# A change to a kernel

A Trainium2 kernel in raw Bass. Each change is traced through the code before it is run; then its result is given, and at the end why.

## The inputs

The reference program's inputs, by name, type and shape:

~~~text
x: float32 [4, 256, 256]
fside_BxS2xS2_0: float32 [4, 256, 256]
ctx_1024: float32 [4, 256, 128]
L0_attn_Wq: float32 [256, 256]
L0_attn_Wk: float32 [256, 256]
L0_attn_Wv: float32 [256, 256]
L0_attn_Wo: float32 [256, 256]
L0_ffn_w_gate: float32 [256, 1024]
L0_ffn_w_up: float32 [256, 1024]
L0_ffn_w_down: float32 [1024, 256]
L1_attn_norm_w: float32 [256]
L1_attn_W_skip: float32 [512, 256]
L1_attn_W_in: float32 [512, 256]
L1_attn_conv_w: float32 [512, 1, 4]
L1_attn_conv_b: float32 [512]
L1_attn_W_d1: float32 [128, 512]
L1_attn_W_d2: float32 [512, 128]
L1_attn_b_d2: float32 [512]
L1_attn_W_Bm: float32 [16, 512]
L1_attn_W_Cm: float32 [16, 512]
L1_attn_A_log: float32 [512, 16]
L1_attn_W_D: float32 [512]
L1_attn_W_out: float32 [256, 512]
L1_xattn_Wq: float32 [128, 128]
L1_xattn_bq: float32 [128]
L1_xattn_Wk: float32 [128, 128]
L1_xattn_bk: float32 [128]
L1_ffn_router_weight: float32 [32, 256]
L1_ffn_w_gate: float32 [32, 256, 96]
L1_ffn_w_up: float32 [32, 256, 96]
L1_ffn_w_down: float32 [32, 96, 256]
L1_ffn_sw_gate: float32 [256, 512]
L1_ffn_sw_up: float32 [256, 512]
L1_ffn_sw_down: float32 [512, 256]
L1_ffn_sgate_w: float32 [256, 1]
~~~

## The kernel

This version passes the check below. Parts that the changes do not touch are left out, as marked.

~~~python
from contextlib import ExitStack, contextmanager
import numpy as np
import concourse.bass as bass
from concourse import mybir
F32 = mybir.dt.float32
BF16 = mybir.dt.bfloat16
F32R = mybir.dt.float32r
ALU = mybir.AluOpType
ACT = mybir.ActivationFunctionType
AX = mybir.AxisListType
P = 128
B, S, D = 4, 256, 256
# ... lines 13 to 19 left out
EI, NS, R, KC = 512, 16, 128, 4
KE = EI // P
# ... lines 22 to 24 left out
HALF = T // 2
# ... lines 26 to 32 left out
NQ = 4
# ... lines 34 to 42 left out
    def credit(self, eng, passes=1):
        eng.sem_inc(self.sem, passes * self.per)
    def now(self, eng, i, k, lane=0):
        eng.wait_ge(self.sem, (i + 1) * self.per + lane * self.steps + k + 1)
    def before(self, eng, i, k, lane=0):
# ... lines 48 to 52 left out
def buffers(ctx, nc):
    def sb(name, shape, dt=F32):
        return ctx.enter_context(nc.sbuf_tensor(name, shape, dt))
    def ps(name, banks=1):
        return ctx.enter_context(nc.psum_tensor(name, [P, 512 * banks], F32))
# ... lines 58 to 72 left out
class Norm:
    def __init__(self, ctx, nc):
# ... lines 75 to 84 left out
        self.half = sb("plus_half", [P, B * TT])
# ... lines 86 to 109 left out
    def scaled(self, eng, r, b):
        eng.wait_ge(self.rstd_ready, r * B + b + 1)
        for t in range(TT * b, TT * (b + 1)):
            eng.tensor_scalar(self.XN[:, b, t % TT, :], self.X[:, b, t % TT, :],
                              self.mv[:, t, 0:1], self.rstd[:, t:t + 1],
                              ALU.subtract, ALU.mult).then_inc(self.xn_ready, 1)
    def vector(self, eng, r, beside=None):
# ... lines 117 to 122 left out
    def rstd_of(self, eng, r, b):
        at = slice(TT * b, TT * (b + 1))
# ... lines 125 to 128 left out
    def gpsimd(self, eng, r, whole=False):
# ... lines 130 to 146 left out
    def tensor(self, eng, r, banks, src=None, ready=None, per=1):
# ... lines 148 to 160 left out
    def scalar(self, eng, r, banks, scale=None, after=None):
# ... lines 162 to 173 left out
def split_product(eng, out, terms, start=True, stop=True):
# ... lines 175 to 178 left out
class SplitX:
# ... lines 180 to 183 left out
    def half(self, k, i):
        return tuple(x[:, k, i * HALF:(i + 1) * HALF] for x in (self.high, self.low))
    def scalar(self, eng, r, b):
        if b % 2:
            at = slice((b - 1) * S, (b + 1) * S)
# ... lines 189 to 194 left out
    def low_of(self, eng, b, bank=None):
        eng.wait_ge(self.high_ready, b + 1)
        at = slice(b * S, (b + 1) * S)
        whole = self.nm.xnT[:, :, at] if bank is None else bank[:, :].rearrange("p (k t) -> p k t", k=KD)
        eng.tensor_tensor(self.low[:, :, at], whole, self.high[:, :, at].bitcast(F32), ALU.subtract).then_inc(self.low_ready, 1)
    def vector(self, eng):
        for i in range(2):
            at = slice(i * HALF, (i + 1) * HALF)
# ... lines 203 to 219 left out
def load_weights(eng, w, dram):
    for name, (tile, sem) in w.items():
        eng.dma_start(tile[(slice(None),) * len(tile.shape)], dram[name]).then_inc(sem, 16)
def attention(nc, nm, w, split, dram, diag):
    with ExitStack() as ctx:
# ... lines 225 to 259 left out
        def widen_low(eng, name):
            high, low = wide[name]
            for k in range(KD):
                eng.wait_ge(w_high[name], k + 1)
                if name == "wq":
                    for r in range(2):
                        op = eng.scalar_tensor_tensor(twice(low, k)[:, :, r, :], once(name, k)[:, :, r, :], HD ** -0.5,
                                                      twice(high, k)[:, :, r, :].bitcast(F32), ALU.mult, ALU.subtract)
# ... lines 268 to 289 left out
        def _(eng):
            nm.sems.clear_stale(eng)
            eng.memset(nm.mhalf[:, :], -0.5).then_inc(nm.consts, 1)
            eng.memset(nm.half[:, :], 0.5).then_inc(nm.consts, 1)
# ... lines 294 to 322 left out
        def _(eng):
            def project(b, n):
                name, bank = ("wq", "wk")[n % 2], bank_of(b, n)
                for a in range(2):
                    at = slice((n // 2 * 2 + a) * P, (n // 2 * 2 + a + 1) * P)
# ... lines 328 to 337 left out
            def scores(step, pair):
# ... lines 339 to 342 left out
                for h in range(TT):
                    for part in (KH, KL):
                        for a in range(2):
                            at = slice(32 * (2 * pair + a), 32 * (2 * pair + a + 1))
# ... lines 347 to 358 left out
            def scoresT(step, pair):
# ... lines 360 to 363 left out
                for c in range(TT):
                    for n in range(3):
                        for a in range(2):
                            at = slice(32 * (2 * pair + a), 32 * (2 * pair + a + 1))
# ... lines 368 to 483 left out
        def _(eng):
# ... lines 485 to 488 left out
            def parts(b, n):
                i = 4 * b + n
                eng.wait_ge(high_r, i + 1)
                at = slice(n // 2 * 2, n // 2 * 2 + 2)
                bank = bank_of(b, n)[:, :].rearrange("p (a t) -> p a t", a=2)
                if n % 2 == 0:
                    tile = Q[:, b % 2, at, :]
                    eng.scalar_tensor_tensor(tile, tile.bitcast(F32), masks[:, 0:1], bank, ALU.mult, ALU.add).then_inc(part_r, 1)
# ... lines 497 to 507 left out
            def normalise(step):
# ... lines 509 to 517 left out
                for h in range(TT):
                    op = eng.tensor_tensor(
                        normed(b)[:, h, g * GH * HD:(g + 1) * GH * HD].rearrange("p (j c) -> p j c", j=GH),
                        view[:, h, :, 0:HD], rden[:, h, :, None].to_broadcast((P, GH, HD)), ALU.mult)
# ... lines 522 to 528 left out
            def weight_amax(b):
# ... lines 530 to 532 left out
                for at, channels in ((slice(0, 2), w["fsT"][0][:, b, :, :]), (slice(2, 3), w["ctxT"][0][:, b, :])):
# ... lines 534 to 577 left out
        def _(eng):
# ... lines 579 to 582 left out
            def keep_xnT(b, bank):
# ... lines 584 to 587 left out
                at = slice(b * S, (b + 1) * S)
# ... lines 589 to 658 left out
def quantised(nc, nm, w, dram):
    with ExitStack() as ctx:
# ... lines 661 to 695 left out
        def _(eng):
            nm.gpsimd(eng, 1)
            for l in lanes:
                rt_r.of(eng, l, 0)
                eng.tensor_tensor(root[:, l, :], ratio[:, l, :], nm.half[:, 0:2], ALU.pow).then_inc(root_r.sem, 1)
            for l in lanes:
                rt2_r.of(eng, l, 0)
                eng.tensor_tensor(root2[:, l, :], ratio2[:, l, :], nm.half[:, 0:1], ALU.pow).then_inc(root2_r.sem, 1)
# ... lines 704 to 812 left out
        def _(eng):
# ... lines 814 to 821 left out
            for l in lanes:
                amf_r.of(eng, l, 0)
                eng.tensor_tensor(ratio[:, l, :], amf[:, l, :], nm.recip_w[:, l, 0:2], ALU.mult).then_inc(rt_r.sem, 1)
# ... lines 825 to 829 left out
            for l in lanes:
# ... lines 831 to 835 left out
                eng.tensor_scalar(sc[:, l, :], ra[:, l, :], EPS_Q, 1.0 / QMAX, ALU.max, ALU.mult).then_inc(sc_r.sem, 1)
# ... lines 837 to 841 left out
            for l in lanes:
                xs_r.of(eng, l, 0)
                gu_r.of(eng, l, 0)
                eng.scalar_tensor_tensor(gd[:, l, :], K[l][1][:, 0:S], sc[:, l, 2:3], XS[:, l, :],
                                         ALU.mult, ALU.mult).then_inc(gd_r.sem, 1)
                eng.scalar_tensor_tensor(ud[:, l, :], K[l][1][:, S:2 * S], sc[:, l, 3:4], XS[:, l, :],
                                         ALU.mult, ALU.mult).then_inc(ud_r.sem, 1)
            for l in lanes:
                sg_r.of(eng, l, 0)
                ud_r.of(eng, l, 0)
                eng.tensor_tensor(aa[:, l, :], sg[:, l, :], ud[:, l, :], ALU.mult).then_inc(aa_r.sem, 1)
# ... lines 853 to 857 left out
                eng.tensor_tensor(ratio2[:, l, :], amf2[:, l, :], nm.recip_w[:, l, 2:3], ALU.mult).then_inc(rt2_r.sem, 1)
# ... lines 859 to 863 left out
            for l in lanes:
# ... lines 865 to 868 left out
                eng.tensor_scalar(sc2[:, l, :], ra2[:, l, :], EPS_Q, 1.0 / QMAX, ALU.max, ALU.mult).then_inc(sc2_r.sem, 1)
# ... lines 870 to 875 left out
            for l in lanes:
                yy_r.of(eng, l, 0)
                ws_r.of(eng, l, 0)
                for h in range(TT):
                    eng.scalar_tensor_tensor(yd[:, l, h, :], K[l][1][:, h * D:(h + 1) * D], sc2[:, l, h:h + 1], WS[:, l, :],
                                             ALU.mult, ALU.mult).then_inc(y_r.sem, 1)
# ... lines 882 to 885 left out
def sparse(nc, nm, w, dram):
    with ExitStack() as ctx:
# ... lines 888 to 890 left out
        C = sb("s_wins", [P, 6, HALF], BF16)
# ... lines 892 to 896 left out
        NB = 3
        GP, UP = [ps(f"s_gate{n}") for n in range(NB)], [ps(f"s_up{n}") for n in range(NB)]
        OUT = [ps(f"s_out{n}") for n in range(2)]
        NT, STEPS = HALF // P, 4
        g_ps, u_ps, sg_r, ab_r, h_r, c_r, w1_r, w2_r, hs_r, hh_r, hl_r, o_ps, x_added = (
            nm.sems.new(f"s_{n}") for n in ("gate_ps", "up_ps", "silu_r", "abs_r", "h_r", "wins_r", "sums1_r", "sums2_r",
# ... lines 903 to 916 left out
        def _(eng):
            nm.tensor(eng, 2, OUT)
            def gates(q, j):
                u, at = 4 * q + j, (4 * (q % 2) + j) * P
                if u >= NB:
                    eng.wait_ge(sg_r, u - NB + 1)
                    eng.wait_ge(h_r, u - NB + 1)
                for bank, name, c in ((GP[u % NB], "f_gate", g_ps), (UP[u % NB], "f_up", u_ps)):
                    split_product(eng, bank[:, :], [
                        (w[name + "_high"][:, k, at:at + P], w[name + "_low"][:, k, at:at + P],
                         *x.half(k, q // 2)) for k in range(KD)]).then_inc(c, 1)
            def downs(q):
                for j in range(4):
# ... lines 930 to 935 left out
                    for t in range(NT):
                        rows = slice(t * P, (t + 1) * P)
# ... lines 938 to 949 left out
        def _(eng):
# ... lines 951 to 957 left out
            for q in range(STEPS):
                for j in range(4):
                    u = 4 * q + j
                    eng.wait_ge(g_ps, u + 1)
                    if u >= 2:
                        eng.wait_ge(h_r, u - 1)
                    eng.activation(SG[:, u % 2, :], GP[u % NB][:, :], ACT.Silu).then_inc(sg_r, 1)
                    if q and j == 0:
                        highs(q - 1)
                    eng.wait_ge(h_r, u + 1)
# ... lines 968 to 972 left out
        def _(eng):
            nm.vector(eng, 2)
            x.vector(eng)
            def wins(q, a, b, n):
# ... lines 977 to 979 left out
                eng.tensor_tensor(C[:, n, :], A[:, a, :], A[:, b, :], ALU.is_ge).then_inc(c_r, 1)
# ... lines 981 to 990 left out
            for q in range(STEPS):
                for j in range(4):
# ... lines 993 to 997 left out
                    eng.tensor_tensor(H[:, j, :], SG[:, u % 2, :], UP[u % NB][:, :], ALU.mult).then_inc(h_r, 1)
# ... lines 999 to 1003 left out
                for j, (a, b) in enumerate(((0, 2), (5, 3), (2, 5), (4, 3))):
                    eng.tensor_tensor(W1[:, j, :], C[:, a, :], C[:, b, :], ALU.add).then_inc(w1_r, 1)
                for j, (a, b, op) in enumerate(((W1[:, 0, :], C[:, 4, :], ALU.add), (W1[:, 1, :], C[:, 0, :], ALU.subtract),
                                                (C[:, 1, :], W1[:, 2, :], ALU.subtract), (W1[:, 3, :], C[:, 1, :], ALU.add))):
                    eng.wait_ge(w1_r, 4 * q + j + 1)
                    eng.tensor_tensor(W2[:, j, :], a, b, op).then_inc(w2_r, 1)
                for j, (least, op) in enumerate(((2.0, ALU.is_ge), (1.0, ALU.is_ge), (0.0, ALU.is_ge), (1.0, ALU.is_le))):
# ... lines 1011 to 1013 left out
                    eng.scalar_tensor_tensor(HS[:, j, :], W2[:, j, :], least, H[:, j, :], op, ALU.mult).then_inc(hs_r, 1)
# ... lines 1015 to 1017 left out
def scan_inputs(nc, nm, w, dram, keep):
    with ExitStack() as ctx:
# ... lines 1020 to 1024 left out
        room = keep.M[:, 1, :, :, :].rearrange("p q k f -> p (q k f)").rearrange("p (a b k e) -> p a b k e", a=2, b=2, k=KD)
# ... lines 1026 to 1053 left out
        def half(t, e, i):
# ... lines 1055 to 1058 left out
        def _(eng):
            for i in range(2):
                bc_r.now(eng, i, 0)
                at = slice(i * HALF, (i + 1) * HALF)
                eng.dma_start(keep.c_dram[:, at], bc[NS:2 * NS, at]).then_inc(bc_out, 16)
                eng.wait_ge(bc_out, 16 * (i + 1))
                if i == 0:
                    for m in range(2):
                        keep.load_c(eng, m)
                    eng.wait_ge(keep.diag.zeroed, 16 * 2 * B)
                bt_r.now(eng, i, 1)
                for b in range(2 * i, 2 * i + 2):
                    keep.diag.write(eng, b, keep.bT)
                if i == 0:
                    eng.wait_ge(keep.diag.written, 16 * 4)
                    keep.load_m(eng, 0)
                    sk_ps.now(eng, 1, 3)
                    keep.load_m(eng, 1)
        @block.gpsimd
        def _(eng):
# ... lines 1079 to 1081 left out
            eng.tensor_tensor(sq[:, :], nm.rstd[:, :], nm.rstd[:, :], ALU.mult).then_inc(ms_ready, 1)
            eng.wait_ge(ms_ready, 1)
            eng.tensor_tensor(ss[:, :], sq[:, :], nm.mv[:, :, 1], ALU.mult).then_inc(ms_ready, 1)
# ... lines 1085 to 1093 left out
        def _(eng):
# ... lines 1095 to 1100 left out
            with eng.Fori(0, 2) as i:
                eng.wait_ge(x.low_ready, i + 1)
                for e in range(KE):
                    for bank, name, out_c, used in ((IN[e % 2], "m_in", in_ps, cin_r), (SK[e % 2], "m_skip", sk_ps, gt_r)):
                        (used.now(eng, i, e - 2) if e >= 2 else used.before(eng, i, e + 2))
                        cols = slice(e * P, (e + 1) * P)
                        split_product(eng, bank[:, :], [
                            (w_high[name][:, k, cols], w_low[name][:, k, cols], half(x.high, k, i), half(x.low, k, i))
                            for k in range(KD)]).then_inc(out_c.sem, 1)
            with eng.Fori(0, 2) as i:
                d1_r.before(eng, i, 0)
                for e in range(KE):
                    x2_r.now(eng, i, e)
                    mm = eng.matmul(D1[:, :], w["m_d1"][0][:, e, :], half(keep.x2, e, i), start=(e == 0), stop=(e == KE - 1))
                mm.then_inc(d1_ps.sem, 1)
                bt_r.before(eng, i, 1)
                for e in range(KE):
                    with fresh_addresses(nc):
                        mm = eng.matmul(BC[0:2 * NS, :], w["m_bc"][0][:, e, :], half(keep.x2, e, i), start=(e == 0),
# ... lines 1120 to 1139 left out
        def _(eng):
# ... lines 1141 to 1146 left out
            eng.activation(keep.A[:, :], a_log, ACT.Exp).then_inc(a_ready, 1)
            for e in range(KE):
                eng.activation(keep.skip[:, e, :], nm.ident[:, :], ACT.Copy, scale=w_d[:, e:e + 1])
            nm.scalar(eng, 3, D2, norm_w, after=x.scalar)
            nm.load_table(eng, ACT.Silu)
            with eng.Fori(0, 2) as i:
                for e in range(KE):
# ... lines 1154 to 1158 left out
                    eng.activation(half(keep.gate, e, i), SK[e % 2][:, :], ACT.Silu).then_inc(gt_r.sem, 1)
                    if e:
                        cv_r.now(eng, i, e - 1)
                        eng.activation(half(keep.x2, e - 1, i), cv[:, (e - 1) % 2, :, :].rearrange("p b t -> p (b t)"),
                                       ACT.Silu, bias=conv_b[:, e - 1:e]).then_inc(x2_r.sem, 1)
                cv_r.now(eng, i, KE - 1)
                eng.activation(half(keep.x2, KE - 1, i), cv[:, (KE - 1) % 2, :, :].rearrange("p b t -> p (b t)"),
                               ACT.Silu, bias=conv_b[:, KE - 1:KE]).then_inc(x2_r.sem, 1)
            with eng.Fori(0, 2) as i:
# ... lines 1168 to 1188 left out
                for n in range(2):
                    turned = BC[:, n * NBLK * NS:(n + 1) * NBLK * NS].rearrange("p (k q n) -> p q k n", k=NBLK, q=NQ)
                    with fresh_addresses(nc):
                        eng.activation(keep.bT[:, bass.ds(2 * i + n, 1), :, :, :].rearrange("p a q k n -> p (a q) k n"), turned,
                                       ACT.Copy).then_inc(bt_r.sem, 1)
        @block.vector
        def _(eng):
# ... lines 1196 to 1204 left out
            for t in range(NT):
                eng.wait_ge(nm.xn_ready, 3 * NT + t + 1)
                eng.tensor_scalar(XR[:, t // TT, t % TT, :], nm.XN[:, t // TT, t % TT, :], rms[:, t:t + 1], None,
                                  ALU.mult).then_inc(xr_ready, 1)
            low_weights(1, "m_skip")
            x.vector(eng)
            eng.wait_ge(padded, 1)
            eng.wait_ge(a_ready, 1)
            eng.tensor_scalar(keep.A[:, :], keep.A[:, :], -1.0, None, ALU.mult).then_inc(a_ready, 1)
            def relu_z(i, e):
                d2_ps.now(eng, i, e)
                az_r.now(eng, i, e)
                eng.tensor_scalar(half(keep.delta, e, i), D2[e % 2][:, :], b_d2[:, e:e + 1], 0.0, ALU.add, ALU.max)\
                   .then_inc(rz_r.sem, 1)
            def delta(i, e):
                lz_r.now(eng, i, e)
                rz_r.now(eng, i, e)
                eng.tensor_tensor(half(keep.delta, e, i), half(keep.delta, e, i), lz[:, e % 2, :], ALU.add).then_inc(dl_r.sem, 1)
            with eng.Fori(0, 2) as i:
                for e in range(KE):
                    cin_r.now(eng, i, e)
                    (x2_r.now(eng, i, e - 2) if e >= 2 else x2_r.before(eng, i, e + 2))
                    eng.tensor_scalar(cv[:, e % 2, :, :], cin[:, e % 2, :, 0:S], conv_w[:, e * KC:e * KC + 1], None,
                                      ALU.mult).then_inc(tap_r.sem, 1)
                    for q in range(1, KC):
                        tap_r.now(eng, i, 3 * e + q - 1)
                        eng.scalar_tensor_tensor(cv[:, e % 2, :, :], cin[:, e % 2, :, q:q + S],
                                                 conv_w[:, e * KC + q:e * KC + q + 1], cv[:, e % 2, :, :],
                                                 ALU.mult, ALU.add).then_inc((cv_r if q == KC - 1 else tap_r).sem, 1)
            with eng.Fori(0, 2) as i:
                bh_r.now(eng, i, 0)
                with fresh_addresses(nc):
                    eng.tensor_tensor(b_parts[:, :, 1, :], b_rows(i), b_parts[:, :, 0, :].bitcast(F32),
                                      ALU.subtract).then_inc(bl_r.sem, 1)
                for e in range(KE):
                    relu_z(i, e)
                for e in range(KE):
                    delta(i, e)
class Diagonals:
    def __init__(self, nc):
        self.dram = nc.dram_tensor("diag_scratch", (B, 2, TB * (ROW + NS // NQ)), F32, kind="Internal").ap()
        self.zeroed = nc.alloc_semaphore("m_diag_zeroed")
        self.written = nc.alloc_semaphore("m_diag_written")
    def region(self, b, g):
        return self.dram[b:b + 1, g:g + 1, :].rearrange("a c f -> (a c f)")
    def zero(self, eng, zeros):
        for b in range(B):
            for g in range(2):
                eng.dma_start(self.region(b, g).rearrange("(t f) -> t f", t=TB),
                              zeros.to_broadcast((TB, ROW + NS // NQ))).then_inc(self.zeroed, 16)
    def write(self, eng, b, bT):
        n = NS // NQ
        for g in range(2):
            places = self.region(b, g).rearrange("(t f) -> t f", t=TB)[:, 0:ROW].rearrange("t (c s) -> t c s", c=NQ * NBLK)
            eng.dma_start(places[:, :, 0:n], bT[g * TB:(g + 1) * TB, b, :, :, :].rearrange("p q k n -> p (q k) n"))\
               .then_inc(self.written, 16)
class Keep:
    def __init__(self, ctx, nc, w, diag):
        self.diag = diag
        sb, _ = buffers(ctx, nc)
        self.x2, self.gate = sb("m_x2T", [P, KE, T]), sb("m_gateT", [P, KE, T])
        self.delta = sb("m_deltaT", [P, KE, T])
        self.A = sb("m_A", [P, KE * NS])
        self.skip = sb("m_skip_diag", [P, KE, P])
        n = NS // NQ
        rows = sb("m_C", [P, 2, 2, n, S])
        third = w["m_wide"][0][:, :, :, :].rearrange("p a k e -> p (a k e)").rearrange("p (q n t) -> p q n t", q=2, n=n)
        self.C = [rows[:, 0, :, :, :], rows[:, 1, :, :, :], third]
        self.bT = sb("m_bT", [P, B, NQ, NBLK, n])
        self.c_in = [nc.alloc_semaphore(f"m_c_in{i}") for i in range(3)]
        self.M = sb("m_b_diag", [P, 2, NQ, NBLK, TB * n], F32R)
        self.m_in = [nc.alloc_semaphore(f"m_diag_in{i}") for i in range(2)]
        self.c_dram = nc.dram_tensor("c_scratch", (NS, T), F32, kind="Internal").ap()
    def load_c(self, eng, m):
        n, b, half = NS // NQ, m // 2, m % 2
        rows = self.c_dram[2 * half * n:2 * (half + 1) * n, b * S:(b + 1) * S].rearrange("(q n) t -> q n t", q=2)
        eng.dma_start(self.C[m % 3], rows[None, :, :, :].to_broadcast((P, 2, n, S))).then_inc(self.c_in[m % 3], 16)
    def load_m(self, eng, b):
        for g in range(2):
            rows = self.diag.region(b, g)[0:TB * ROW].rearrange("(t f) -> t f", f=ROW)
            eng.dma_start(self.M[g * TB:(g + 1) * TB, b % 2, :, :, :].rearrange("p q k f -> p (q k f)").bitcast(F32), rows)\
               .then_inc(self.m_in[b % 2], 16)
def scan(nc, nm, w, dram, keep):
    with ExitStack() as ctx:
# ... lines 1289 to 1295 stand in the diff
        ST = sb("m_dxT", [P, KE, NBLK, 2, P], F32R)
        room = nm.XN[:, :, :, :].rearrange("p b h f -> p (b h f)")
        dx = room[:, 0:2 * S].rearrange("p (r t) -> p r t", r=2)
        twice = room[:, 2 * S:6 * S].rearrange("p (r k g t) -> p r k g t", r=2, k=NBLK, g=2)
        yT = nm.xnT[:, :, :].rearrange("p r (e t) -> p r e t", e=KE)
        U = [ps(f"m_u{n}", 2) for n in range(2)]
        YA, YB, TP = [ps(f"m_y{n}") for n in range(2)], ps("m_y_crossed"), ps("m_dxT_ps")
        y_crossed = sb("m_y_crossed_sb", [P, 2, S])
        swap = sb("m_swap", [P, P])
        Y, O = ([bank[:, n * S:(n + 1) * S] for bank in YA] for n in range(2))
        LAST_O = [U[0][:, n * 2 * S:n * 2 * S + S] for n in range(TT)]
        sem = lambda n: nm.sems.new(n)
        dec_r, u_r, h_r, p_r, y_r = (sem(f"m_{n}_r") for n in ("decay", "u", "h", "p", "y"))
        dx_r, twice_r, high_r, low_r, tp_r = (sem(f"m_{n}") for n in ("dx_r", "dx_twice", "dxT_high", "dxT_low", "dxT_ps_r"))
        yT_r, o_r, x_r = (sem(f"m_{n}") for n in ("yT_r", "o_r", "x_r"))
        part_r, whole_r, swapped = (sem(f"m_{n}") for n in ("y_part_r", "y_whole_r", "y_swap_r"))
        block = ctx.enter_context(nc.Block())
        def at(k):
            return k // (KE * NQ), k // NQ % KE, k % NQ
        @block.sync
        def _(eng):
            keep.load_c(eng, 2)
            eng.wait_ge(keep.diag.written, 16 * 2 * B)
            for m in range(3, 2 * B):
                b, half = (m - 3) // 2, (m - 3) % 2
# ... lines 1321 to 1327 stand in the diff
            def repeat(p):
                eng.wait_ge(dx_r, p + 1)
                if p >= 2:
                    eng.wait_ge(tp_r, p - 1)
                eng.activation(twice[:, p % 2, :, :, :],
                               dx[:, p % 2, :].rearrange("p (k t) -> p k t", t=TB)[:, :, None, :].to_broadcast((P, NBLK, 2, TB)),
                               ACT.Copy).then_inc(twice_r, 1)
            def high(p):
                eng.wait_ge(tp_r, p + 1)
                if p >= KE:
                    eng.wait_ge(u_r, NQ * (p - KE) + NQ)
                eng.activation(ST[:, p % KE, :, 0, :], TP[:, :].rearrange("p (k e) -> p k e", k=NBLK), ACT.Copy).then_inc(high_r, 1)
            def decays(k):
                b, e, q = at(k)
                if k >= ND:
                    eng.wait_ge(h_r, k - ND + 1)
                for n in range(NN):
                    s = e * NS + q * NN + n
                    a = eng.activation(dec[:, k % ND, n, :], keep.delta[:, e, b * S:(b + 1) * S], ACT.Exp, scale=keep.A[:, s:s + 1])
                a.then_inc(dec_r, 1)
            def parts(slot):
                eng.wait_ge(y_r, NQ * slot + NQ)
                if slot >= 2:
                    eng.wait_ge(whole_r, slot - 1)
                eng.activation(y_crossed[:, slot % 2, :], YB[:, 0:S], ACT.Copy).then_inc(part_r, 1)
            for n in range(2):
                op = eng.activation(swap[:, n * P // 2:(n + 1) * P // 2], nm.ident[:, (1 - n) * P // 2:(2 - n) * P // 2], ACT.Copy)
            op.then_inc(swapped, 1)
            repeat(0)
            repeat(1)
            high(0)
            decays(0)
            repeat(2)
            high(1)
            decays(1)
            high(2)
            decays(2)
            for k in range(3, UNITS):
                slot, q = (k - 3) // NQ, (k - 3) % NQ
                if q == 0 and slot + AHEAD < SLOTS:
                    repeat(slot + AHEAD)
                if q == 2 and slot + AHEAD < SLOTS:
                    high(slot + AHEAD)
                decays(k)
                if k % NQ == 1 and k // NQ >= 2:
                    parts(k // NQ - 2)
            parts(SLOTS - 2)
            parts(SLOTS - 1)
        @block.gpsimd
        def _(eng):
            def product(p):
                b, e = p // KE, p % KE
                at_b = slice(b * S, (b + 1) * S)
                if p >= 2:
                    eng.wait_ge(twice_r, p - 1)
                eng.tensor_tensor(dx[:, p % 2, :], keep.delta[:, e, at_b], keep.x2[:, e, at_b], ALU.mult).then_inc(dx_r, 1)
            product(0)
# ... lines 1385 to 1398 stand in the diff
        @block.vector
        def _(eng):
            def low(p):
                eng.wait_ge(high_r, p + 1)
                eng.tensor_tensor(ST[:, p % KE, :, 1, :], TP[:, :].rearrange("p (k e) -> p k e", k=NBLK),
                                  ST[:, p % KE, :, 0, :].bitcast(F32), ALU.subtract).then_inc(low_r, 1)
            def gated(slot):
                b, e = slot // KE, slot % KE
                eng.wait_ge(whole_r, slot + 1)
                if e == 0 and b >= 2:
                    eng.wait_ge(o_r, TT * (b - 1))
                eng.tensor_tensor(yT[:, b % 2, e, :], Y[slot % 2], keep.gate[:, e, b * S:(b + 1) * S],
                                  ALU.mult).then_inc(yT_r, 1)
            def add(b, h):
                eng.wait_ge(o_r, TT * b + h + 1)
                o = O[(KE - 1 + h) % 2] if b < B - 1 else LAST_O[h]
                eng.tensor_tensor(nm.X[:, b, h, :], nm.X[:, b, h, :], o, ALU.add).then_inc(x_r, 1)
            def scans(k):
                b, e, q = at(k)
                eng.wait_ge(dec_r, k + 1)
                eng.wait_ge(u_r, k + 1)
                if k >= NB:
                    eng.wait_ge(y_r, k - NB + 1)
                inputs = U[k % 2][:, :].rearrange("p (t n) -> p n t", n=NN)
                for n in range(NN):
                    h = eng.tensor_tensor_scan(hb[:, k % NB, n, :], dec[:, k % ND, n, :], inputs[:, n, :], 0.0, ALU.mult, ALU.add)
                h.then_inc(h_r, 1)
            for p in range(AHEAD):
                low(p)
            for k in range(UNITS):
                slot, q = k // NQ, k % NQ
                scans(k)
                if q == 3 and slot + AHEAD < SLOTS:
                    low(slot + AHEAD)
                if q == 1 and slot >= 2:
                    gated(slot - 2)
                if q == 3 and slot > KE and slot % KE in (1, 2):
                    add(slot // KE - 1, slot % KE - 1)
            gated(SLOTS - 2)
            gated(SLOTS - 1)
            for b in range(B - 1):
                eng.wait_ge(x_r, TT * (b + 1))
                nm.statistics(eng, 4, b)
            for h in range(TT):
                add(B - 1, h)
            eng.wait_ge(x_r, TT * B)
            nm.statistics(eng, 4, B - 1)
        @block.tensor
        def _(eng):
            eng.wait_ge(w["m_out"][1], 16)
            def turn(p):
                eng.wait_ge(twice_r, p + 1)
                if p:
                    eng.wait_ge(low_r, p)
                for k in range(NBLK):
                    mm = eng.transpose(TP[:, k * P:(k + 1) * P], twice[:, p % 2, k, :, :].rearrange("p g t -> p (g t)"),
                                       nm.ident[:, :])
                mm.then_inc(tp_r, 1)
            def inputs(k):
                b, e, q = at(k)
                if k >= 2:
                    eng.wait_ge(h_r, k - 1)
                if q == 0:
                    eng.wait_ge(low_r, k // NQ + 1)
                if e == 0 and q == 0:
                    eng.wait_ge(keep.m_in[b % 2], 32 * (b // 2 + 1))
                for t in range(NBLK):
                    for a in range(2):
                        mm = eng.matmul(U[k % 2][:, t * TB * NN:(t + 1) * TB * NN], ST[:, e, t, a, :], M[:, b % 2, q, t, :],
                                        start=(a == 0), stop=(a == 1))
                mm.then_inc(u_r, 1)
            def skip(slot):
                b, e = slot // KE, slot % KE
                if slot >= 2:
                    eng.wait_ge(yT_r, slot - 1)
                if slot > KE and e in (1, 2):
                    eng.wait_ge(x_r, TT * (b - 1) + e)
                eng.matmul(Y[slot % 2], keep.skip[:, e, :], keep.x2[:, e, b * S:(b + 1) * S], start=True, stop=False,
                           skip_group_check=True)
            def sums(k):
# ... lines 1479 to 1485 stand in the diff
                        out = slice(64 * ((r + n) % 2), 64 * ((r + n) % 2 + 1))
                        bank = YB if n % 2 else YA[slot % 2]
                        mm = eng.matmul(bank[out, 0:S], nm.ident[rows, rows], hb[rows, k % NB, n, :],
                                        start=(q == 0 and n == 1), stop=(q == NQ - 1 and n == NN - 1), skip_group_check=True)
                mm.then_inc(y_r, 1)
            def whole(slot):
                eng.wait_ge(part_r, slot + 1)
                eng.matmul(Y[slot % 2], swap[:, :], y_crossed[:, slot % 2, :], start=False, stop=True,
                           skip_group_check=True).then_inc(whole_r, 1)
            def out_product(b, h, out, rows=range(KE)):
                eng.wait_ge(yT_r, min(KE * b + KE + h, SLOTS) if KE - 1 in rows else KE * b + KE - 1)
                for e in rows:
                    mm = eng.matmul(out, yT[:, b % 2, e, h * P:(h + 1) * P], w["m_out"][0][:, e, :],
                                    start=(e == 0), stop=(e == KE - 1))
                if KE - 1 in rows:
                    mm.then_inc(o_r, 1)
            eng.wait_ge(swapped, 1)
            for p in range(AHEAD):
                turn(p)
            for k in range(UNITS + LAG + 1):
                slot, q = k // NQ, k % NQ
                if k < UNITS:
                    inputs(k)
                if LAG <= k < UNITS + LAG:
                    if (k - LAG) % NQ == 0:
                        skip((k - LAG) // NQ)
                    sums(k - LAG)
                if q == 1 and slot >= 2:
                    whole(slot - 2)
                if q == 2 and slot + AHEAD < SLOTS:
                    turn(slot + AHEAD)
                if q == 3 and KE < slot < SLOTS and slot % KE in (1, 2):
                    h = slot % KE - 1
                    out_product(slot // KE - 1, h, O[slot % 2])
            for h in range(TT):
                out_product(B - 1, h, LAST_O[h], range(KE - 1))
            for h in range(TT):
                out_product(B - 1, h, LAST_O[h], range(KE - 1, KE))
def selective_scan(nc, nm, w, dram, diag):
    with ExitStack() as ctx:
        keep = Keep(ctx, nc, w, diag)
        scan_inputs(nc, nm, w, dram, keep)
        nm.sems.next_phase()
        scan(nc, nm, w, dram, keep)
def context_attention(nc, nm, w, dram):
    with ExitStack() as ctx:
        sb, ps = buffers(ctx, nc)
        qkT = sb("c_qkT", [P, B, 2, S])
        nmax, sums, rs = sb("c_neg_max", [P, B, TT]), sb("c_sums", [P, B, TT]), sb("c_rsums", [P, B, TT])
        E, AN = sb("c_exp", [P, B, TT, S]), sb("c_probs", [P, B, TT, S])
        AT = sb("c_probsT", [P, B, KD, S])
        BANK = [ps(f"c_bank{b}") for b in range(B)]
        LN = [ps(f"c_ln{n}") for n in range(2)]
        q_ps, e_ps, t_ps, o_ps, qk_sb, ex, at_sb, mx, rs_r, an_r, x_added = (
            nm.sems.new(f"c_{n}") for n in ("qk_ps", "energy_ps", "turned_ps", "out_ps", "qk_sb", "exp", "probsT", "max",
                                            "rsums", "probs", "x_added"))
        qk = w["x_qk"][0]
        block = ctx.enter_context(nc.Block())
        @block.gpsimd
        def _(eng):
            nm.gpsimd(eng, 4)
            nm.sems.clear_stale(eng)
        @block.tensor
        def _(eng):
            eng.wait_ge(w["ctxT"][1], 16)
            eng.wait_ge(w["x_qk"][1], 16)
            for b in range(B):
                for n in range(2):
                    mm = eng.matmul(BANK[b][:, n * S:(n + 1) * S], qk[:, n * P:(n + 1) * P], w["ctxT"][0][:, b, :],
                                    start=True, stop=True)
                mm.then_inc(q_ps, 1)
            for b in range(B):
                eng.wait_ge(qk_sb, 2 * b + 2)
                for h in range(TT):
                    mm = eng.matmul(BANK[b][:, h * S:(h + 1) * S], qkT[:, b, 0, h * P:(h + 1) * P], qkT[:, b, 1, :],
                                    start=True, stop=True)
                mm.then_inc(e_ps, 1)
            nm.tensor(eng, 4, LN)
            for b in range(B):
                eng.wait_ge(an_r, TT * (b + 1))
                for h in range(TT):
                    for k in range(KD):
                        mm = eng.transpose(BANK[b][:, k * S + h * P:k * S + (h + 1) * P], AN[:, b, h, k * P:(k + 1) * P],
                                           nm.ident[:, :])
                mm.then_inc(t_ps, 1)
            eng.wait_ge(nm.xnT_ready, 5 * B)
            for b in range(B):
                eng.wait_ge(at_sb, b + 1)
                for h in range(TT):
                    at = b * S + h * P
                    for k in range(KD):
                        mm = eng.matmul(BANK[b][:, h * S:(h + 1) * S], nm.xnT[:, k, at:at + P], AT[:, b, k, :],
                                        start=(k == 0), stop=(k == KD - 1))
                mm.then_inc(o_ps, 1)
        @block.scalar
        def _(eng):
            for b in range(B):
                eng.wait_ge(q_ps, b + 1)
                for n in range(2):
                    eng.activation(qkT[:, b, n, :], BANK[b][:, n * S:(n + 1) * S], ACT.Identity,
                                   bias=qk[:, 2 * P + n:2 * P + n + 1]).then_inc(qk_sb, 1)
            for b in range(B):
                eng.wait_ge(mx, b + 1)
# ... lines 1589 to 1596 left out
        def _(eng):
# ... lines 1598 to 1603 left out
            for b in range(B):
# ... lines 1605 to 1607 left out
                for h in range(TT):
                    eng.tensor_scalar(AN[:, b, h, :], E[:, b, h, :], rs[:, b, h:h + 1], None, ALU.mult).then_inc(an_r, 1)
# ... lines 1610 to 1615 left out
def experts(nc, nm, w, dram, out):
    with ExitStack() as ctx:
# ... lines 1618 to 1685 left out
        def _(eng):
# ... lines 1687 to 1691 left out
            def share(i, slots, first, last):
                for r in range(slots):
                    eng.wait_ge(c_in[r][0], 16 * i + 16)
                    eng.wait_ge(c_in[r][1], 16 * i + 16)
                    for h in range(2):
# ... lines 1697 to 1699 left out
                        eng.tensor_tensor(AC[:, h, :], GU[:, h, :], CB[:, r, h * HALF:(h + 1) * HALF], ALU.mult).then_inc(ac_r.sem, 1)
            passes(eng, share)
        @block.tensor
        def _(eng):
# ... lines 1704 to 1719 left out
            def down(r, h, ready, start=False, stop=False):
                ready()
                at = slice(2 * KD * P, None)
                for t in range(HT):
                    n = h * HT + t
                    rows = slice(t * P, (t + 1) * P)
# ... lines 1726 to 1729 left out
            def chunks(i, slots, first, last):
                for u in range(2 * slots):
# ... lines 1732 to 1740 left out
                    for bank, at, cnt in ((GP[h], 0, g_ps), (UP[h], KD * P, u_ps)):
                        cols = lambda k: slice(at + k * P, at + (k + 1) * P)
                        split_product(eng, bank[:, :], [(WH[:, r, cols(k)], WL[:, r, cols(k)], *x.half(k, h))
# ... lines 1744 to 1796 left out
        def _(eng):
# ... lines 1798 to 1829 left out
            eng.tensor_tensor(SH[:, :, 0:NX], SH0[:, :, :], rtot[:, :, None].to_broadcast((P, NT, NX)), ALU.mult).then_inc(sh_r, 1)
# ... lines 1831 to 1835 left out
            def gated(i, slots, first, last):
                for u in range(2 * slots):
# ... lines 1838 to 1842 left out
                    eng.tensor_tensor(GU[:, u % 2, :], SG[:, u % 2, :], UP[u % 2][:, :], ALU.mult).then_inc(gu_r.sem, 1)
# ... lines 1844 to 1877 left out
def layout(i):
# ... lines 1879 to 1884 left out
    out = {
        "zeros": np.zeros((1, ROW + NS // NQ), np.float32),
# ... lines 1887 to 1929 left out
~~~

## The check

Each version is built for the chip and then run in the instruction-level simulator with its race detector on. The run must end, and the outputs must be finite and agree with the reference within bounds. A version can fail by a data race, a semaphore race, a deadlock, NaN or inf, wrong values, a read of memory that it has not written, or a refusal by the build. The simulator fills memory that was never written with NaN and refuses most reads of bytes that still belong to an earlier tile.

## Change 1, to the kernel above

~~~diff
--- before.py
+++ after.py
@@ -1289,7 +1289,7 @@
         sb, ps = buffers(ctx, nc)
         NN = NS // NQ
         UNITS, SLOTS, PAIRS = B * KE * NQ, B * KE, B * KE * NQ // 2
-        NB, ND, LAG, AHEAD = 6, 3, 5, 3
+        NB, ND, LAG, AHEAD = 6, 3, 4, 3
         dec = sb("m_decay", [P, ND, NN, S])
         hb = sb("m_h", [P, NB, NN, S])
         M = keep.M
@@ -1321,7 +1321,7 @@
                 if half and b + 2 < B:
                     eng.wait_ge(u_r, (b + 1) * KE * NQ)
                     keep.load_m(eng, b + 2)
-                eng.wait_ge(p_r, (b * KE + KE - 1) * 2 + half + 1)
+                eng.wait_ge(p_r, (b * KE + KE - 1) * NQ + 2 * half + 2)
                 keep.load_c(eng, m)
         @block.scalar
         def _(eng):
@@ -1385,14 +1385,17 @@
             product(1)
             product(2)
             product(3)
-            for j in range(PAIRS):
-                b, e, q = at(2 * j)
-                m = 2 * b + q // 2
-                eng.wait_ge(h_r, 2 * j + 2)
-                if e == 0:
+            for k in range(UNITS):
+                b, e, q = at(k)
+                m, j = 2 * b + q // 2, k // 2
+                eng.wait_ge(h_r, k + 1)
+                if e == 0 and q % 2 == 0:
                     eng.wait_ge(keep.c_in[m % 3], 16 * (m // 3) + 16)
-                at_h = slice(2 * j % NB, 2 * j % NB + 2)
-                eng.tensor_tensor(hb[:, at_h, :, :], hb[:, at_h, :, :], keep.C[m % 3], ALU.mult).then_inc(p_r, 1)
+                eng.tensor_tensor(hb[:, k % NB, :, :], hb[:, k % NB, :, :], keep.C[m % 3][:, q % 2, :, :],
+                                  ALU.mult).then_inc(p_r, 1)
+                if q % 2 == 0:
+                    continue
+                q -= 1
                 if q == 0 and j // 2 + 4 < SLOTS:
                     product(j // 2 + 4)
             nm.sems.clear_stale(eng)
@@ -1479,7 +1482,7 @@
                 slot, q = k // NQ, k % NQ
                 if q == 0 and slot:
                     eng.wait_ge(part_r, slot)
-                eng.wait_ge(p_r, k // 2 + 1)
+                eng.wait_ge(p_r, k + 1)
                 for n in range(NN):
                     for r in range(2):
                         rows = slice(64 * r, 64 * (r + 1))
~~~

### Trace

1. The diff in order.
   - `LAG` goes from 5 to 4, which moves `skip`/`sums` in the tensor queue and sets the length of `range(UNITS + LAG + 1)`.
   - Sync: the `p_r` threshold before `load_c(m)` counts units instead of pairs.
   - GpSimd: the pair loop becomes a unit loop over `hb[:, k % NB]` and `keep.C[m % 3][:, q % 2]`, with one `p_r` increment per unit. The `c_in` wait applies only at even `q`, and `product` follows a `continue` and `q -= 1`.
   - Tensor: `sums(k)` waits for `p_r >= k + 1`.

2. Constants: `KE = 512 // 128 = 4`, `NQ = 4`, `B = 4`. Hence `UNITS = 64`, `SLOTS = 16`, `NN = 16 // 4 = 4`.

3. Does the GpSimd product have legal shapes and settled inputs? `hb` is `[P, 6, 4, S]`, so one unit is `[P, 4, S]`. `keep.C[m]` is `[P, 2, 4, S]`, and index `q % 2` gives `[P, 4, S]`. All operands are in SBUF. Unit 0 waits for `h_r >= 1`, unit 33 for `h_r >= 34`, and unit 63 for `h_r >= 64`; each is the count after that unit's last scan. The odd unit follows its even partner in the queue, whose `c_in` wait gated the sequencer on the whole `load_c`. This closes.

4. Does `product` keep its place? At `k = 1`, `j = 0` and `q` becomes 0, so `product(4)` runs. At `k = 3`, `q` becomes 2 and none runs. At `k = 45`, `j = 22` and `product(15)` runs; at `k = 49` the guard `12 + 4 < 16` stops it. Overwriting slot `p % 2` of `dx` is covered by `twice_r >= p - 1`.

5. Does sync reload `C` too early? `m = 3` gives `b = 0, half = 0`, threshold `3*4 + 2 = 14`, so units 0 to 13 are done. Buffer 0 held rows 0, used last at `e = 3, q = 1`, unit 13. `m = 4` gives threshold 16, and its last user is unit 15. `m = 7` gives `b = 2, half = 0`, threshold `11*4 + 2 = 46`; rows 4 in buffer 1 are used last at unit 45. All match.

6. `sums(k)` reads `hb[.., k % NB]` after `p_r >= k + 1`, which is exactly unit k. `scans(k)` overwrites the slot after `y_r >= k - 5`, meaning `sums(k - 6)` completed. The ring closes.

7. Does the earlier `skip`/`sums` upset the PSUM groups? `skip(s)` now comes at tensor trip `4s + 4`. `whole(s - 2)`, which ends the earlier group in `YA[s % 2]`, comes at `4s + 1`. `out_product` into the other half of that bank comes at `4s + 3`, and `skip` then waits for `x_r`. Its `start=True` therefore comes when neither neighbour is still needed. By the Trainium skill's PSUM page a `first_mm` clears the bank's bits and not its data, so this order matters and holds. `gated(s - 2)` reads the bank before `skip`, through `yT_r >= s - 1`.

8. Can the middle now block in a cycle? `sums(4s)` at trip `4s + 4` waits for `part_r >= s`. Scalar issues `parts(s - 1)` at its trip `4s + 5`, behind `decays(4s + 5)`, which needs `h_r >= 4s + 3`. Vector then needs `u_r >= 4s + 3`, and the tensor queue has already issued inputs through `4s + 4`. Scalar's `high(s + 3)` needs `tp_r >= s + 4`, and `turn(s + 3)` was at tensor trip `4s + 2`. Vector before that needs `whole(s - 2)`, at tensor trip `4s + 1`. For `s = 1` the numbers are `part_r >= 1`, `h_r >= 7`, `u_r >= 7`, with inputs through 8 issued. No cycle in the steady state. The condition on `x_r` in `skip(5)` at trip 24 is met by `add(0, 0)` at vector trip 23, whose `out_product` is at tensor trip 23.

9. Does the tensor loop still reach every tail call? It runs `k` from 0 to `64 + 4 = 68`. `sums` covers `k - 4` from 0 to 63, at trips 4 to 67, so all 64 are present. `whole(slot - 2)` runs only where `q == 1`, at trip `4 * slot + 1`. `whole(0)` is at trip 9, `whole(7)` at trip 37, `whole(14)` at trip 65 (slot 16). `whole(15)` needs slot 17, trip `4 * 17 + 1 = 69`.

10. The range stops at 68. With `LAG = 5` it ran to 69, which explains the `+ 1` in the passing code. Now `whole(15)` is never issued.

11. Does another line supply that increment? `whole_r` is raised only by `.then_inc(whole_r, 1)` in `whole`. The loops after the main one call only `out_product`. The total is therefore 15, for slots 0 to 14.

12. Who waits? Vector's last `gated` call is `gated(SLOTS - 1)`, that is `eng.wait_ge(whole_r, slot + 1)` with slot 15, which asks for 16. It stops there, and `yT_r` stays at 15. Tensor issues the partial products with `yT_r >= 4*3 + 3 = 15`, which passes. It then asks `min(4*3 + 4 + h, 16) = 16` for row 3, never met. `parts(15)` on scalar does finish: `y_r >= 64` and `whole_r >= 14` both hold.

13. Weighing: the data handoffs and ring counts close, and no race or bad access precedes the tail in the printed lines. The missing sixteenth `whole` is certain on every schedule, since it is a matter of trip count. Vector and tensor should be left waiting for ever at the end of the scan phase, before any output depends on the missing half sum. The forecast is a hang.

Verdict before the run: it deadlocks (chance of passing: 2 in 100).

### Result

The version deadlocked.

~~~text
DeadlockException: Deadlock detected!
simulate(): machine quiescent with 24 timeline(s) still parked — deadlock:
  core 0 I-5924: parked on SemWait { wait: SyncWait { sync_type: semaphore, id: 150, ant_name: Some("m_y_whole_r"), wait_mode: sem_ge_imm, wait_value: Some(16), wait_reg: None }, receive_overhead_ns: 7 }
  core 0 I-7330: parked on SemWait { wait: SyncWait { sync_type: semaphore, id: 146, ant_name: Some("m_yT_r"), wait_mode: sem_ge_imm, wait_value: Some(16), wait_reg: None }, receive_overhead_ns: 29 }
[cut]
~~~

## Trying a fix

Steps 9 to 12 hold: `whole(15)` needs trip 69, but `LAG = 4` ends the loop at 68. `m_y_whole_r` waiting for 16 is vector's `gated(15)`; `m_yT_r` waiting for 16 is tensor's last `out_product`. The message is cut there. The bound must follow `NQ`.

~~~diff
--- before.py
+++ after.py
@@ -1506,5 +1506,5 @@
             for p in range(AHEAD):
                 turn(p)
-            for k in range(UNITS + LAG + 1):
+            for k in range(UNITS + NQ + 2):
                 slot, q = k // NQ, k % NQ
                 if k < UNITS:
~~~

The range now has 64 + 4 + 2 = 70 trips, so trip 69 gives slot 17, `q == 1` and `whole(15)`. Its `part_r >= 16` comes from `parts(15)`, which needs only `y_r >= 64` and `whole_r >= 14`. Trip 68 still issues nothing, and `sums` keeps its own guard. The remaining risk is a race or a later fault that the hang hid, in the per-unit `p_r` counts or after the scan; the recounted handoffs close, so passing is likely. Chance of passing: 90 in 100.

The patched version passed the check.

The pass confirms that trip 69 and its `whole(15)` were what the scan's tail lacked; the patched version was not run on a chip. The patch cures the fault and gives up no part of the change. One detail of the cause is off: the `out_product` that waits is the one with `h = 0`, and one more follows it.

## Why change 1 failed

The deciding rule comes from the code: a wait above the total of all increments is never met. Before the change a lag of 5 happened to carry the `+ 1` to the trip that the last `whole` needs. A chip would hang too, since the increment is absent from the program; the Trainium skill's hang page names an unsatisfiable set of semaphore waits as a usual cause.

The trace in hindsight. The forecast was right, and steps 9 to 12 decided it. The patched version's pass settles, for the checker, the unit-wise `p_r` counts and the shorter lag examined in steps 3 to 8. The deciding steps rested on printed lines alone.

To carry over. When a lag constant of a software pipeline changes, recompute the last trip of the shared loop for every call gated by a residue such as `q == 1`, and compare each semaphore's total with its largest wait.
